# Pool engine's row-sum halving tree: one two-slot buffer halved in place, with its ordering across units and batches

A Trainium2 kernel in raw Bass, reviewed for correctness before it was run.

## The reference

~~~python
import numpy as np
import jax
import jax.numpy as jnp
def _softmax(x, axis=-1):
    return jax.nn.softmax(x, axis=axis)
def _gelu(x):
    return jax.nn.gelu(x, approximate=True)
def _silu(x):
    return jax.nn.silu(x)
def _sigmoid(x):
    return jax.nn.sigmoid(x)
def _layernorm(x, axis=-1, eps=1e-05):
    m = jnp.mean(x, axis=axis, keepdims=True)
    v = jnp.var(x, axis=axis, keepdims=True)
    return (x - m) / jnp.sqrt(v + eps)
def _scatter_add(tgt, idx, src, axis=0):
    return tgt.at[idx].add(src)
def _segment_sum(src, seg, n):
    return jax.ops.segment_sum(src, seg, n)
kernel_name = 'mk_adj_preln_d1_adj_r2_a94aad'
def setup_inputs(seed: int=0):
    np.random.seed(seed)
    _w = jnp.asarray
    def _rec_inputs():
        import jax
        import jax.numpy as jnp
        _gk = jax.random.key(seed)
        x = 7.22e-05 + 1 * jax.random.normal(jax.random.fold_in(_gk, 1), (8, 1024, 512), jnp.float32)
        _a = jax.random.bernoulli(jax.random.fold_in(_gk, 2), 0.015625, (8, 1024, 1024))
        _a = jnp.logical_or(_a, jnp.swapaxes(_a, -1, -2))
        _a = jnp.logical_or(_a, jnp.eye(1024, dtype=bool))
        _af = _a.astype(jnp.float32)
        _af = _af * jax.random.uniform(jax.random.fold_in(_gk, 3), (8, 1024, 1024), jnp.float32, 0.05, 4.42607)
        adj = _af
        return (x, adj)
    x, adj = _rec_inputs()
    def _L0_gnn_setup():
        import jax, jax.numpy as jnp
        import numpy as np
        NUM_HEADS = 16
        key = jax.random.key(seed)
        ks = jax.random.split(key, 7)
        B, N, D = (16, 256, 512)
        return {'x': jax.random.normal(ks[0], (B, N, D), dtype=jnp.float32), 'spatial_encoding': jax.random.normal(ks[1], (B, N, N), dtype=jnp.float32), 'edge_encoding': jax.random.normal(ks[2], (B, N, N), dtype=jnp.float32), 'Wq': jax.random.normal(ks[3], (D, D), dtype=jnp.float32) * D ** (-0.5), 'Wk': jax.random.normal(ks[4], (D, D), dtype=jnp.float32) * D ** (-0.5), 'Wv': jax.random.normal(ks[5], (D, D), dtype=jnp.float32) * D ** (-0.5), 'Wo': jax.random.normal(ks[6], (D, D), dtype=jnp.float32) * D ** (-0.5)}
    _L0_gnn_all = _L0_gnn_setup()
    _L0_gnn_in = {k: v for k, v in _L0_gnn_all.items() if k in ('Wq', 'Wk', 'Wv', 'Wo')}
    del _L0_gnn_all
    return {'x': x, 'adj': adj, 'L0_gnn_Wq': _L0_gnn_in['Wq'], 'L0_gnn_Wk': _L0_gnn_in['Wk'], 'L0_gnn_Wv': _L0_gnn_in['Wv'], 'L0_gnn_Wo': _L0_gnn_in['Wo']}
def reference(x, adj, L0_gnn_Wq, L0_gnn_Wk, L0_gnn_Wv, L0_gnn_Wo):
    import jax
    import jax.numpy as jnp
    def _L0_gnn_ref(x, spatial_encoding, edge_encoding, Wq, Wk, Wv, Wo):
        import jax, jax.numpy as jnp
        import numpy as np
        NUM_HEADS = 16
        B, N, D = x.shape
        H = NUM_HEADS
        hd = D // H
        scale = D ** (-0.5)
        def split_heads(t):
            return t.reshape(B, N, H, hd).transpose(0, 2, 1, 3)
        q = split_heads(x @ Wq.T)
        k = split_heads(x @ Wk.T)
        v = split_heads(x @ Wv.T)
        bias = (spatial_encoding + edge_encoding)[:, None]
        a = jnp.einsum('bhnd,bhmd->bhnm', q, k) * scale + bias
        row_nonzero = jnp.any(a != 0, axis=-1, keepdims=True)
        a = jnp.where(row_nonzero, a, -jnp.inf)
        p = jax.nn.softmax(a, axis=-1)
        p = jnp.where(jnp.isnan(p), 0.0, p)
        o = jnp.einsum('bhnm,bhmd->bhnd', p, v)
        o = o.transpose(0, 2, 1, 3).reshape(B, N, D)
        return o @ Wo.T
    h = jnp.maximum(_layernorm(x, axis=-1), 0.0)
    x = x + _L0_gnn_ref(h, adj, adj, L0_gnn_Wq, L0_gnn_Wk, L0_gnn_Wv, L0_gnn_Wo)
    return x
_drawn_inputs = setup_inputs
def setup_inputs(seed=0):
    import zlib
    import numpy as np
    out = dict(_drawn_inputs(seed))
    spreads = {}
    factors = {'L0_gnn_Wq': 3.331, 'L0_gnn_Wk': 3.282}
    for name, (base, spread) in spreads.items():
        noise = np.random.default_rng([zlib.crc32(name.encode()), seed]).standard_normal(out[name].shape)
        drawn = base * np.exp(spread * noise) if base else spread * noise
        out[name] = jnp.asarray(drawn.astype(out[name].dtype))
    for name, factor in factors.items():
        out[name] = (out[name] * factor).astype(out[name].dtype)
    return out
~~~

## The kernel before

This version failed with a data race:

~~~text
RaceCondition: Single-core race (core 0)
WRITE(tree2) without proper synchronization with prior op READ(tree2) which is Pool instruction #107, but this WRITE is only synchronized with Pool instructions through #106.
Prior Instruction I-1348 :  PL TensorTensor wait:S[tree_second_step]>=R[Pool_tmp_1337] out=[dt.float32@leaf_set:[[1024, 128], [1, 128]]] in=[dt.float32@tree2_set:[[256, 128], [1, 128]], dt.float32@tree2_set+128:[[256, 128], [1, 128]]] op=AluOpType.add  update:S[leaf_ready]++1
Current Instruction I-1350 :  PL TensorTensor wait:S[scores_read_by_gpsimd]>=R[Pool_tmp_1343] out=[dt.float32@tree2_set:[[256, 128], [1, 256]]] in=[dt.float32@tree1_set+512:[[1024, 128], [1, 256]], dt.float32@tree1_set+768:[[1024, 128], [1, 256]]] op=AluOpType.add  update:S[tree_second_step]++1
~~~

~~~python
from contextlib import ExitStack
import numpy as np
import concourse.bass as bass
from concourse import mybir
ALU = mybir.AluOpType
ACT = mybir.ActivationFunctionType
AX = mybir.AxisListType
F32 = mybir.dt.float32
F32R = mybir.dt.float32r
I32 = mybir.dt.int32
P = 128
B, N, D, HEADS = 8, 1024, 512, 16
HD = D // HEADS
HPG = P // HD
G = HEADS // HPG
NT = N // P
MC = N // P
DC = D // P
HALF = N // 2
UPG = NT * HPG
U = G * UPG
PAIR = 2 * HPG
NP = U // PAIR
LEAF = 128
EPS = 1e-5
NEWTON = 3
RSQRT_BITS = float(0x5F3759DF)
QSCALE = float(D) ** -0.5 / 2.0
HI, LO = 0, 1
PRODUCTS = ((HI, HI), (HI, LO), (LO, HI))
PROJECT_QK = (("k", 0), ("k", 1), ("q", 0), ("q", 1))
PROJECT_V = (("v", 0), ("vt", 0), ("v", 1), ("vt", 1))
SIDE = [(1 + 2 * s, kind, 0, i) for s, (kind, i) in enumerate(PROJECT_V)]
SIDE += [(g * UPG + s, kind, g + 1, i) for g in range(G - 1)
         for s, (kind, i) in zip((9, 13, 17, 21, 23, 25, 27, 29), PROJECT_QK + PROJECT_V)]
LAST = (G - 1) * UPG
SIDE += [(LAST + 2 * t + 1, "ln", G, t) for t in range(NT)]
SIDE += [(LAST + s, kind, G, i) for s, kind, i in (
    (17, "k", 0), (18, "out", 0), (19, "out", 1), (22, "k", 1), (25, "out", 2), (26, "q", 0),
    (27, "out", 3), (30, "q", 1), (31, "out", 4))]
SIDE += [(U, "out", G, i) for i in (5, 6, 7)]
LEAD = 2
SIDE += [(PAIR * (n + 1), "r", 0, n) for n in range(NP)]
SIDE.sort(key=lambda s: (s[0], s[1] != "r"))
assert all(sum(s[0] == u for s in SIDE) <= 1 for u in range(U))
FIRST = [(0, "ln", 0, t) for t in range(NT)] + [(0, kind, 0, i) for kind, i in PROJECT_QK]
SPLIT = ("k", "q", "ln")
N_SIDE, N_FIRST = len(SIDE), len(FIRST)
N_SPLIT = sum(s[1] in SPLIT for s in SIDE)
N_FIRST_SPLIT = sum(s[1] in SPLIT for s in FIRST)
STACKS = 4 * HPG
def at_slot(slot):
    for n, (at, kind, g, i) in enumerate(SIDE):
        if at == slot:
            yield n, sum(t[1] in SPLIT for t in SIDE[:n]), kind, g, i
def first_pieces():
    for n, (_, kind, g, i) in enumerate(FIRST):
        yield n, sum(t[1] in SPLIT for t in FIRST[:n]), kind, g, i
def beside_product(u):
    return u > 0 and u % PAIR == 0
def scores_in(u):
    if beside_product(u):
        return [u + LEAD, u + LEAD + 1]
    return [] if beside_product(u - 1) else [u + LEAD]
def number(kind, g, i):
    return next(n for n, s in enumerate(SIDE) if s[1:] == (kind, g, i))
def unit(u):
    g, s = divmod(u, UPG)
    return g, s // HPG, s % HPG
WEIGHTS = ("k", "q", "v")
def weight_load(kind, g):
    return len(WEIGHTS) * g + WEIGHTS.index(kind)
def adj_attention_block(nc, x, adj, wq, wk, wv, wo, y):
    with ExitStack() as ctx:
        def sb(name, shape, dt=F32):
            return ctx.enter_context(nc.sbuf_tensor(name, shape, dt))
        def sem(name):
            return ctx.enter_context(nc.semaphore(name))
        w_split = nc.dram_tensor("w_split", [3, G, P, 2 * DC * P], F32, kind="Internal").ap()
        o_split = nc.dram_tensor("o_split", [2, G, P, N], F32, kind="Internal").ap()
        ident = sb("ident", [P, P])
        hT = [sb("hT_hi", [P, DC, N], F32R), sb("hT_lo", [P, DC, N], F32R)]
        w_proj = sb("w_proj", [P, 2, 2, DC, P], F32R)
        w_out = sb("w_out", [P, 2, DC, D], F32R)
        qf = sb("qf", [P, 2, HALF], F32R)
        kf = sb("kf", [P, 2, HALF], F32R)
        vTh = sb("vTh", [P, HALF])
        q_stack = sb("q_stack", [P, HPG, N], F32R)
        k_stack = sb("k_stack", [P, 2, HPG, N], F32R)
        v_sb = sb("v_sb", [P, 2, MC, P])
        adj_sb = sb("adj_sb", [P, 2, N])
        neg_a = sb("neg_a", [P, 2, N])
        prob = sb("prob", [P, 2, N])
        probT = sb("probT", [P, HPG, MC, 2 * P])
        x_ln = sb("x_ln", [P, 2, D])
        x_res = sb("x_res", [P, 2, D])
        o_norm = sb("o_norm", [P, 2 * P])
        o_hl = sb("o_hl", [P, 2, 2 * P], F32R)
        o_in = sb("o_in", [P, 2, 2, G, P], F32R)
        tree1 = sb("tree1", [P, 2, 512])
        tree2 = sb("tree2", [P, 256])
        leaf = sb("leaf", [P, PAIR, LEAF])
        neg_max = sb("neg_max", [P, 2, PAIR])
        neg_sum = sb("neg_sum", [P, PAIR])
        nonzero = sb("nonzero", [P, PAIR])
        rec_sum = sb("rec_sum", [P, PAIR])
        rec = sb("rec", [P, PAIR])
        row_sum = sb("row_sum", [P, 2, PAIR])
        rec_rep = sb("rec_rep", [P, 2, HPG, HD])
        row_stats = sb("row_stats", [P, 11])
        bn, mean_var = row_stats[:, 0:6], row_stats[:, 6:8]
        var_eps, rstd, newton = row_stats[:, 8:9], row_stats[:, 9:10], row_stats[:, 10:11]
        ps = ctx.enter_context(nc.psum_tensor("ps", [P, 8, HALF], F32))
        side = ps[:, 7, :]
        heads_out = ps[:, 6, 0:2 * P]
        s_apart = sem("waits_carried_apart")
        s_zero, s_ident = sem("ident_zeroed"), sem("ident_ready")
        s_wload = [sem(f"weights_loaded_{i}") for i in range(4)]
        s_wt, s_whi, s_wlo = sem("weights_turned"), sem("weights_hi"), sem("weights_lo")
        s_wst = sem("weights_stored")
        s_adj = [sem("adj_loaded_0"), sem("adj_loaded_1")]
        s_x = [sem("x_ln_loaded_0"), sem("x_ln_loaded_1")]
        s_xr = [sem("x_res_loaded_0"), sem("x_res_loaded_1")]
        s_wp = [sem("w_proj_loaded_0"), sem("w_proj_loaded_1")]
        s_oin = [sem("o_in_loaded_0"), sem("o_in_loaded_1")]
        s_kst = sem("k_stacked")
        s_qst = [sem("q_stacked_0"), sem("q_stacked_1")]
        s_qk, s_max, s_exp = sem("scores_ready"), sem("max_ready"), sem("probs_ready")
        s_tree1, s_leaf = sem("scores_read_by_gpsimd"), sem("leaf_ready")
        s_tree2, s_leafsum = sem("tree_second_step"), sem("leaves_summed")
        s_turn = sem("probs_turned")
        s_copy = [sem("first_half_copied"), sem("second_half_copied")]
        s_rr, s_rstep = sem("rec_rep_ready"), sem("rec_step")
        s_pv1, s_pv = sem("first_chunks_read"), sem("heads_ready")
        s_norm, s_ohi, s_olo = sem("o_norm_ready"), sem("o_hi_ready"), sem("o_lo_ready")
        s_ost = sem("o_stored")
        s_piece, s_hi, s_evac = sem("piece_ready"), sem("piece_hi"), sem("piece_evacuated")
        s_bn, s_mv, s_ve, s_guess = sem("bn_ready"), sem("mean_var_ready"), sem("var_eps_ready"), sem("rstd_guessed")
        s_newton, s_xn = sem("newton_step"), sem("xn_ready")
        s_y = [sem("y_stored_0"), sem("y_stored_1")]
        w_dram = (wk, wq, wv, wo)
        w_stage = [hT[0][:].rearrange("p c (h e) -> p (c h) e", h=2), hT[1][:].rearrange("p c (h e) -> p (c h) e", h=2),
                   k_stack[:, 0].rearrange("p c (h e) -> p (c h) e", h=2), w_out[:].rearrange("p s c e -> p (s c) e")]
        w_raw = probT[:].rearrange("p h c n -> p (h c n)").rearrange("p (w o d) -> p w o d", w=4, o=DC)
        block = ctx.enter_context(nc.Block())
        def pieces_before(b):
            return 0 if b is None else N_FIRST + b * N_SIDE
        def splits_before(b):
            return 0 if b is None else N_FIRST_SPLIT + b * N_SPLIT
        def groups_before(b):
            return 0 if b is None else b * G
        def norms_before(b):
            return 0 if b is None else NT + b * NT
        def apart(eng):
            eng.sem_inc(s_apart, 1)
        @block.sync
        def _(sp):
            def load_weights(load):
                g, which = divmod(load, len(WEIGHTS))
                sp.dma_start(w_proj[:, load % 2].rearrange("p s c e -> p (s c e)").bitcast(F32),
                             w_split[which, g % G]).then_inc(s_wp[load % 2], 16)
            def stack(kind, g, half):
                cols = slice(half * HALF, (half + 1) * HALF)
                for h in range(HPG):
                    dims = slice(h * HD, (h + 1) * HD)
                    for r in range(4):
                        rows = slice(r * HD, (r + 1) * HD)
                        if kind == "k":
                            sp.dma_start(k_stack[rows, g % 2, h, cols].bitcast(F32),
                                         kf[dims, r % 2, :].bitcast(F32)).then_inc(s_kst, 16)
                        else:
                            sp.dma_start(q_stack[rows, h, cols].bitcast(F32),
                                         qf[dims, r // 2, :].bitcast(F32)).then_inc(s_qst[half], 16)
            def load_x(b, t):
                sp.dma_start(x_ln[:, t % 2, :], x[b, t * P:(t + 1) * P, :]).then_inc(s_x[t % 2], 16)
            def load_adj(b, t):
                sp.dma_start(adj_sb[:, t % 2, :], adj[b, t * P:(t + 1) * P, :]).then_inc(s_adj[t % 2], 16)
            def store_heads(b, n):
                cols = slice((n % 4) * 2 * P, (n % 4 + 1) * 2 * P)
                sp.wait_ge(s_ohi, b * NP + n + 1)
                apart(sp)
                sp.wait_ge(s_olo, b * NP + n + 1)
                apart(sp)
                sp.dma_start(o_split[:, n // 4, :, cols].rearrange("s p n -> p s n"),
                             o_hl[:].bitcast(F32)).then_inc(s_ost, 16)
            def load_out_inputs(b, t):
                rows = slice(t * P, (t + 1) * P)
                if t >= 2:
                    sp.wait_ge(s_y[t % 2], 16 * (b * (NT // 2) + t // 2))
                    apart(sp)
                sp.dma_start(x_res[:, t % 2, :], x[b, rows, :]).then_inc(s_xr[t % 2], 16)
                sp.wait_ge(s_ost, 16 * (b * NP + (G - 1) * 4 + t // 2 + 1))
                apart(sp)
                for part in (HI, LO):
                    sp.dma_start(o_in[:, t % 2, part].bitcast(F32), o_split[part, :, :, rows].rearrange("g p n -> p g n")
                                 ).then_inc(s_oin[t % 2], 16)
            def after_piece(b, xb, n, kind, g, i):
                done = pieces_before(b) + n + 1
                if kind == "ln" and i + 2 < NT:
                    sp.wait_ge(s_piece, done)
                    apart(sp)
                    load_x(xb, i + 2)
                if kind == "k" or (kind == "q" and (i == 0 or b is None)):
                    if b is not None and kind == "q":
                        sp.wait_ge(s_qk, b * U + (g - 1) * UPG + UPG // 2)
                        apart(sp)
                    sp.wait_ge(s_evac, done)
                    apart(sp)
                    stack(kind, g, i)
                if kind in WEIGHTS and i == 1:
                    sp.wait_ge(s_piece, done)
                    apart(sp)
                    load_weights(weight_load(kind, g) + 2)
                if kind == "out":
                    sp.wait_ge(s_evac, done)
                    apart(sp)
                    sp.dma_start(y[b, i * P:(i + 1) * P, :], x_res[:, i % 2, :]).then_inc(s_y[i % 2], 16)
            for i, w in enumerate(w_dram):
                sp.dma_start(w_raw[:, i], w.rearrange("(o p) d -> p o d", p=P)).then_inc(s_wload[i], 16)
            load_x(0, 0)
            load_x(0, 1)
            load_adj(0, 0)
            for i in range(len(WEIGHTS)):
                sp.wait_ge(s_whi, DC * (i + 1))
                sp.wait_ge(s_wlo, DC * (i + 1))
                for g in range(G):
                    sp.dma_start(w_split[i, g].rearrange("p (s e) -> p s e", e=P),
                                 w_stage[i][:, :, g * P:(g + 1) * P].bitcast(F32)).then_inc(s_wst, 16)
            sp.wait_ge(s_wst, 16 * len(WEIGHTS) * G)
            load_weights(0)
            load_weights(1)
            for n, _, kind, g, i in first_pieces():
                after_piece(None, 0, n, kind, g, i)
            with sp.Fori(0, B) as b:
                nb = (b + 1) % B
                for u in range(U):
                    g, s = divmod(u, UPG)
                    if s % HPG == 0:
                        t = u // HPG + 1
                        if u:
                            sp.wait_ge(s_max, b * U + u)
                            apart(sp)
                        load_adj(b if t < NT * G else nb, t % NT)
                    if u > 0:
                        for n, _, kind, pg, i in at_slot(u - 1):
                            after_piece(b, nb, n, kind, pg, i)
                    if s == UPG - 1:
                        sp.wait_ge(s_qk, b * U + (g + 1) * UPG)
                        apart(sp)
                        sp.wait_ge(s_evac, pieces_before(b) + number("q", g + 1, 1) + 1)
                        apart(sp)
                        stack("q", g + 1, 1)
                    if u >= PAIR + 3 and (u - 3) % PAIR == 0:
                        store_heads(b, (u - 3) // PAIR - 1)
                    if u in (LAST - 4, LAST - 3):
                        load_x(nb, u - LAST + 4)
                    for t, at in ((0, 13), (1, 13), (2, 21), (3, 21), (4, 29), (5, 29)):
                        if u == LAST + at:
                            load_out_inputs(b, t)
                for n, _, kind, pg, i in at_slot(U - 1):
                    after_piece(b, nb, n, kind, pg, i)
                store_heads(b, NP - 1)
                load_out_inputs(b, NT - 2)
                for n, _, kind, pg, i in at_slot(U):
                    after_piece(b, nb, n, kind, pg, i)
                    if kind == "out" and i == NT - 3:
                        load_out_inputs(b, NT - 1)
                for i in range(2):
                    sp.wait_ge(s_y[i], 16 * (b * (NT // 2) + NT // 2))
                    apart(sp)
            for i in range(2):
                sp.wait_ge(s_y[i], 16 * B * NT // 2)
                apart(sp)
                sp.wait_ge(s_wp[i], 16 * (B * G * len(WEIGHTS) // 2 + 2))
                apart(sp)
            sp.wait_ge(s_adj[0], 16 * (B * G * NT // 2 + 1))
            apart(sp)
        @block.gpsimd
        def _(pool):
            def rstd_of(k):
                pool.wait_ge(s_guess, k + 1)
                for step in range(NEWTON):
                    done = (k * NEWTON + step) * 4
                    pool.tensor_tensor(newton[:], rstd[:], rstd[:], ALU.mult).then_inc(s_newton, 1)
                    pool.wait_ge(s_newton, done + 1)
                    pool.tensor_tensor(newton[:], newton[:], var_eps[:], ALU.mult).then_inc(s_newton, 1)
                    pool.wait_ge(s_newton, done + 2)
                    apart(pool)
                    pool.tensor_scalar(newton[:], newton[:], -0.5, 1.5, ALU.mult, ALU.add).then_inc(s_newton, 1)
                    pool.wait_ge(s_newton, done + 3)
                    pool.tensor_tensor(rstd[:], rstd[:], newton[:], ALU.mult).then_inc(s_newton, 1)
                    if step + 1 < NEWTON:
                        pool.wait_ge(s_newton, done + 4)
            def halve_first(b, u):
                pool.wait_ge(s_max, b * U + u + 1)
                pool.tensor_tensor(tree1[:, u % 2, :], neg_a[:, u % 2, 0:512], neg_a[:, u % 2, 512:1024],
                                   ALU.add).then_inc(s_tree1, 1)
            def halve_second(b, u):
                pool.wait_ge(s_tree1, b * U + u + 1)
                pool.tensor_tensor(tree2[:], tree1[:, u % 2, 0:256], tree1[:, u % 2, 256:512],
                                   ALU.add).then_inc(s_tree2, 1)
            def halve_last(b, u):
                pool.wait_ge(s_tree2, b * U + u + 1)
                if u >= PAIR and u % PAIR == 0:
                    pool.wait_ge(s_leafsum, b * NP + u // PAIR)
                pool.tensor_tensor(leaf[:, u % PAIR, :], tree2[:, 0:128], tree2[:, 128:256],
                                   ALU.add).then_inc(s_leaf, 1)
            pool.memset(ident[:], 0.0).then_inc(s_zero, 1)
            pool.wait_ge(s_zero, 1)
            pool.affine_select(out=ident[:], in_=ident[:], compare_op=ALU.not_equal, fill=1.0, base=0,
                               pattern=[[-1, P]], channel_multiplier=1).then_inc(s_ident, 1)
            for t in range(NT):
                rstd_of(t)
            with pool.Fori(0, B) as b:
                for u in range(U):
                    halve_first(b, u)
                    if u:
                        halve_last(b, u - 1)
                    halve_second(b, u)
                    if u >= LAST and (u - LAST) % 2 == 0 and (u - LAST) // 2 < NT:
                        rstd_of(norms_before(b) + (u - LAST) // 2)
                halve_last(b, U - 1)
        @block.tensor
        def _(pe):
            def scores(b, u):
                g, t, h = unit(u)
                if u >= 2:
                    pe.wait_ge(s_max, b * U + u - 1)
                if u % UPG == 0:
                    pe.wait_ge(s_kst, 16 * 2 * STACKS * (b * G + g + 1))
                    pe.wait_ge(s_qst[0], 16 * STACKS * (b * G + g + 1))
                if u % UPG == UPG // 2:
                    pe.wait_ge(s_qst[1], 16 * STACKS * (b * G + g + 1))
                for half in range(2):
                    mm = pe.matmul(ps[:, 2 * (u % 2) + half, :], q_stack[:, h, t * P:(t + 1) * P],
                                   k_stack[:, g % 2, h, half * HALF:(half + 1) * HALF], start=True, stop=True)
                mm.then_inc(s_qk, 1)
            def turn_probs(b, u):
                pe.wait_ge(s_exp, b * U + u + 1)
                for half in range(2):
                    if u:
                        pe.wait_ge(s_copy[half], b * U + u)
                    for c in range(4):
                        mm = pe.transpose(ps[:, 4 + half, c * P:(c + 1) * P],
                                          prob[:, u % 2, (4 * half + c) * P:(4 * half + c + 1) * P], ident[:])
                    mm.then_inc(s_turn, 1)
            def times_v(b, n):
                g = n // 4
                if n:
                    pe.wait_ge(s_norm, b * NP + n)
                pe.wait_ge(s_copy[0], b * U + PAIR * (n + 1))
                pe.wait_ge(s_copy[1], b * U + PAIR * (n + 1))
                pe.wait_ge(s_evac, pieces_before(b) + number("vt", g, 1) + 1)
                for c in range(MC):
                    for h in range(HPG):
                        mm = pe.matmul(ps[h * HD:(h + 1) * HD, 6, 0:2 * P], v_sb[:, g % 2, c, h * HD:(h + 1) * HD],
                                       probT[:, h, c, :], start=(c == 0), stop=(c == MC - 1))
                    if c == MC // 2 - 1:
                        mm.then_inc(s_pv1, 1)
                mm.then_inc(s_pv, 1)
            def piece(b, n, kind, g, i):
                if n or b is not None:
                    pe.wait_ge(s_evac, pieces_before(b) + n)
                if kind in WEIGHTS:
                    load = weight_load(kind, g)
                    if i == 0:
                        loads = 0 if b is None else b * (G * len(WEIGHTS) // 2)
                        pe.wait_ge(s_wp[load % 2], 16 * (loads + load // 2 + 1))
                    for k, (c, (pw, ph)) in enumerate((c, p) for c in range(DC) for p in PRODUCTS):
                        mm = pe.matmul(side, w_proj[:, load % 2, pw, c, :], hT[ph][:, c, i * HALF:(i + 1) * HALF],
                                       start=(k == 0), stop=(k == DC * len(PRODUCTS) - 1))
                elif kind == "vt":
                    for c in range(4):
                        mm = pe.transpose(side[:, c * P:(c + 1) * P], vTh[:, c * P:(c + 1) * P], ident[:])
                elif kind == "ln":
                    pe.wait_ge(s_xn, norms_before(b) + i + 1)
                    for c in range(DC):
                        mm = pe.transpose(side[:, c * P:(c + 1) * P], x_ln[:, i % 2, c * P:(c + 1) * P], ident[:])
                elif kind == "r":
                    pe.wait_ge(s_rr, b * NP + i + 1)
                    for j in range(2):
                        mm = pe.transpose(side[:, j * P:(j + 1) * P],
                                          rec_rep[:, j].rearrange("p h d -> p (h d)"), ident[:])
                else:
                    pe.wait_ge(s_oin[i % 2], 32 * (b * (NT // 2) + i // 2 + 1))
                    for k, (c, (po, pw)) in enumerate((c, p) for c in range(G) for p in PRODUCTS):
                        mm = pe.matmul(side, o_in[:, i % 2, po, c, :], w_out[:, pw, c, :],
                                       start=(k == 0), stop=(k == G * len(PRODUCTS) - 1))
                mm.then_inc(s_piece, 1)
            pe.wait_ge(s_ident, 1)
            for k in range(4 * DC):
                w, ic = divmod(k, DC)
                if ic == 0:
                    pe.wait_ge(s_wload[w], 16)
                if k >= 4:
                    pe.wait_ge(s_wlo, k - 3)
                for oc in range(DC):
                    mm = pe.transpose(ps[:, k % 4, oc * P:(oc + 1) * P],
                                      w_raw[:, w, oc, ic * P:(ic + 1) * P], ident[:])
                mm.then_inc(s_wt, 1)
            pe.wait_ge(s_wlo, 4 * DC)
            for n, _, kind, g, i in first_pieces():
                piece(None, n, kind, g, i)
            for u in range(LEAD):
                scores(0, u)
            with pe.Fori(0, B) as b:
                for u in range(U):
                    for ahead in scores_in(u)[:1]:
                        scores(b, ahead)
                    turn_probs(b, u)
                    for ahead in scores_in(u)[1:]:
                        scores(b, ahead)
                    if beside_product(u):
                        times_v(b, u // PAIR - 1)
                    for n, _, kind, g, i in at_slot(u):
                        piece(b, n, kind, g, i)
                times_v(b, NP - 1)
                for n, _, kind, g, i in at_slot(U):
                    piece(b, n, kind, g, i)
        @block.scalar
        def _(act):
            def probs(b, u):
                n = u // PAIR
                act.wait_ge(s_max, b * U + u + 1)
                if u >= 2:
                    act.wait_ge(s_turn, (b * U + u - 1) * 2)
                act.activation(prob[:, u % 2, :], neg_a[:, u % 2, :], ACT.Exp,
                               bias=neg_max[:, n % 2, u % PAIR:u % PAIR + 1], scale=-1.0,
                               accum_out=row_sum[:, n % 2, u % PAIR:u % PAIR + 1]).then_inc(s_exp, 1)
            def copy_turned(b, u):
                _, t, h = unit(u)
                act.wait_ge(s_turn, (b * U + u) * 2 + 1)
                if u >= PAIR:
                    act.wait_ge(s_pv1, b * NP + u // PAIR)
                act.copy(probT[:, h, 0:4, (t % 2) * P:(t % 2 + 1) * P],
                         ps[:, 4, :].rearrange("p (c n) -> p c n", n=P)).then_inc(s_copy[0], 1)
            def split_hi(b, n, m, kind, g, i):
                if kind not in SPLIT:
                    return
                act.wait_ge(s_piece, pieces_before(b) + n + 1)
                if kind == "k":
                    if b is not None or i:
                        act.wait_ge(s_kst, 16 * STACKS * (groups_before(b) * 2 + 2 * g + i))
                    act.copy(kf[:, HI, :], side).then_inc(s_hi, 1)
                elif kind == "q":
                    if b is not None or i:
                        act.wait_ge(s_qst[1 - i], 16 * STACKS * (groups_before(b) + g + i))
                    act.mul(qf[:, HI, :], side, QSCALE).then_inc(s_hi, 1)
                else:
                    act.activation(hT[HI][:, :, i * P:(i + 1) * P], side.rearrange("p (c n) -> p c n", n=P),
                                   ACT.Relu).then_inc(s_hi, 1)
            def heads_hi(b, n):
                act.wait_ge(s_norm, b * NP + n + 1)
                if n:
                    act.wait_ge(s_ost, 16 * (b * NP + n))
                act.copy(o_hl[:, HI, :], o_norm[:]).then_inc(s_ohi, 1)
            for k in range(4 * DC):
                w, ic = divmod(k, DC)
                act.wait_ge(s_wt, k + 1)
                act.copy(w_stage[w][:, HI * DC + ic, :], ps[:, k % 4, :]).then_inc(s_whi, 1)
            act.wait_ge(s_wst, 16 * len(WEIGHTS) * G)
            for n, m, kind, g, i in first_pieces():
                split_hi(None, n, m, kind, g, i)
            probs(0, 0)
            with act.Fori(0, B) as b:
                for u in range(U):
                    if not beside_product(u - 1):
                        probs(b, u + 1)
                    if u:
                        for n, m, kind, g, i in at_slot(u - 1):
                            split_hi(b, n, m, kind, g, i)
                    if beside_product(u):
                        probs(b, u + 2)
                    copy_turned(b, u)
                    if u > PAIR and u % PAIR == 1:
                        heads_hi(b, u // PAIR - 1)
                heads_hi(b, NP - 1)
                for n, m, kind, g, i in at_slot(U):
                    split_hi(b, n, m, kind, g, i)
        @block.vector
        def _(dve):
            def bias_and_max(b, u):
                _, t, _ = unit(u)
                n = u // PAIR
                tile = u // HPG
                dve.wait_ge(s_qk, b * U + u + 1)
                if u % HPG == 0:
                    dve.wait_ge(s_adj[tile % 2], 16 * (b * (G * NT // 2) + tile // 2 + 1))
                if u >= 2:
                    dve.wait_ge(s_exp, b * U + u - 1)
                    dve.wait_ge(s_tree1, b * U + u - 1)
                apart(dve)
                dve.tensor_tensor_reduce(
                    neg_a[:, u % 2, :], ps[:, 2 * (u % 2):2 * (u % 2) + 2, :].rearrange("p h m -> p (h m)"),
                    adj_sb[:, tile % 2, :], -2.0, 3.0e38, ALU.add, ALU.min,
                    neg_max[:, n % 2, u % PAIR:u % PAIR + 1]).then_inc(s_max, 1)
            def copy_turned(b, u):
                _, t, h = unit(u)
                dve.wait_ge(s_turn, (b * U + u) * 2 + 2)
                if u >= PAIR:
                    dve.wait_ge(s_pv, b * NP + u // PAIR)
                dve.tensor_copy(probT[:, h, 4:8, (t % 2) * P:(t % 2 + 1) * P],
                                ps[:, 5, :].rearrange("p (c n) -> p c n", n=P)).then_inc(s_copy[1], 1)
            def reciprocals(b, n):
                steps = (b * NP + n) * 4
                dve.wait_ge(s_leaf, b * U + PAIR * (n + 1))
                dve.wait_ge(s_exp, b * U + PAIR * (n + 1))
                dve.tensor_reduce(neg_sum[:], leaf[:], AX.X, ALU.add).then_inc(s_leafsum, 1)
                dve.reciprocal(rec_sum[:], row_sum[:, n % 2]).then_inc(s_rstep, 1)
                dve.tensor_scalar(nonzero[:], neg_max[:, n % 2], 0.0, None, ALU.not_equal).then_inc(s_rstep, 1)
                dve.wait_ge(s_leafsum, b * NP + n + 1)
                dve.wait_ge(s_rstep, steps + 2)
                dve.scalar_tensor_tensor(nonzero[:], neg_sum[:], 0.0, nonzero[:], ALU.not_equal, ALU.max
                                         ).then_inc(s_rstep, 1)
                dve.wait_ge(s_rstep, steps + 3)
                dve.tensor_tensor(rec[:], nonzero[:], rec_sum[:], ALU.mult).then_inc(s_rstep, 1)
                dve.wait_ge(s_rstep, steps + 4)
                dve.tensor_copy(rec_rep[:].rearrange("p j h d -> p (j h) d"),
                                rec[:].unsqueeze(2).to_broadcast([P, PAIR, HD])).then_inc(s_rr, 1)
            def tile_stats(b, t):
                k = norms_before(b) + t
                loads = (t // 2 + 1) if b is None else (b * (NT // 2) + NT // 2 + t // 2 + 1)
                dve.wait_ge(s_x[t % 2], 16 * loads)
                dve.bn_stats(bn[:], x_ln[:, t % 2, :]).then_inc(s_bn, 1)
                dve.wait_ge(s_bn, k + 1)
                apart(dve)
                dve.bn_aggr(mean_var[:], bn[:]).then_inc(s_mv, 1)
                dve.wait_ge(s_mv, k + 1)
                dve.tensor_scalar(var_eps[:], mean_var[:, 1:2], EPS, None, ALU.add).then_inc(s_ve, 1)
                dve.wait_ge(s_ve, k + 1)
                dve.tensor_scalar(rstd[:].bitcast(I32), var_eps[:].bitcast(I32), -0.5, RSQRT_BITS,
                                  ALU.mult, ALU.add).then_inc(s_guess, 1)
            def tile_norm(b, t):
                k = norms_before(b) + t
                dve.wait_ge(s_newton, (k + 1) * NEWTON * 4)
                dve.tensor_scalar(x_ln[:, t % 2, :], x_ln[:, t % 2, :], mean_var[:, 0:1], rstd[:, 0:1],
                                  ALU.subtract, ALU.mult).then_inc(s_xn, 1)
            def evacuate(b, n, m, kind, g, i):
                dve.wait_ge(s_piece, pieces_before(b) + n + 1)
                if kind in SPLIT:
                    dve.wait_ge(s_hi, splits_before(b) + m + 1)
                side_c = side.rearrange("p (c n) -> p c n", n=P)
                if kind == "k":
                    op = dve.scalar_tensor_tensor(kf[:, LO, :], side, 1.0, kf[:, HI, :].bitcast(F32),
                                                  ALU.mult, ALU.subtract)
                elif kind == "q":
                    op = dve.scalar_tensor_tensor(qf[:, LO, :], side, QSCALE, qf[:, HI, :].bitcast(F32),
                                                  ALU.mult, ALU.subtract)
                elif kind == "ln":
                    rows = slice(i * P, (i + 1) * P)
                    op = dve.scalar_tensor_tensor(hT[LO][:, :, rows], side_c, 0.0, hT[HI][:, :, rows].bitcast(F32),
                                                  ALU.max, ALU.subtract)
                elif kind == "v":
                    op = dve.tensor_copy(vTh[:], side)
                elif kind == "vt":
                    op = dve.tensor_copy(v_sb[:, g % 2, 4 * i:4 * i + 4, :], side_c)
                elif kind == "r":
                    op = dve.tensor_copy(o_norm[:], side[:, 0:2 * P])
                else:
                    dve.wait_ge(s_xr[i % 2], 16 * (b * (NT // 2) + i // 2 + 1))
                    op = dve.tensor_tensor(x_res[:, i % 2, :], side, x_res[:, i % 2, :], ALU.add)
                op.then_inc(s_evac, 1)
                if kind == "r":
                    dve.wait_ge(s_pv, b * NP + i + 1)
                    dve.wait_ge(s_evac, pieces_before(b) + n + 1)
                    dve.tensor_tensor(o_norm[:], heads_out, o_norm[:], ALU.mult).then_inc(s_norm, 1)
            def heads_lo(b, n):
                dve.wait_ge(s_ohi, b * NP + n + 1)
                dve.tensor_tensor(o_hl[:, LO, :], o_norm[:], o_hl[:, HI, :].bitcast(F32), ALU.subtract
                                  ).then_inc(s_olo, 1)
            for k in range(4 * DC):
                w, ic = divmod(k, DC)
                dve.wait_ge(s_whi, k + 1)
                dve.scalar_tensor_tensor(w_stage[w][:, LO * DC + ic, :], ps[:, k % 4, :], 1.0,
                                         w_stage[w][:, HI * DC + ic, :].bitcast(F32),
                                         ALU.mult, ALU.subtract).then_inc(s_wlo, 1)
            dve.wait_ge(s_wst, 16 * len(WEIGHTS) * G)
            for n, m, kind, g, i in first_pieces():
                if kind == "ln":
                    tile_stats(None, i)
                    tile_norm(None, i)
                evacuate(None, n, m, kind, g, i)
            for u in range(LEAD):
                bias_and_max(0, u)
            with dve.Fori(0, B) as b:
                for u in range(U):
                    for ahead in scores_in(u)[:1]:
                        bias_and_max(b, ahead)
                    if u % PAIR == 2 and u > PAIR:
                        heads_lo(b, u // PAIR - 1)
                    if u:
                        for n, m, kind, g, i in at_slot(u - 1):
                            evacuate(b, n, m, kind, g, i)
                    if u > LAST and (u - LAST) % 2 and (u - LAST) // 2 < NT:
                        tile_norm(b, (u - LAST) // 2)
                    if beside_product(u):
                        reciprocals(b, u // PAIR - 1)
                    for ahead in scores_in(u)[1:]:
                        bias_and_max(b, ahead)
                    copy_turned(b, u)
                    if u >= LAST and (u - LAST) % 2 == 0 and (u - LAST) // 2 < NT:
                        tile_stats(b, (u - LAST) // 2)
                reciprocals(b, NP - 1)
                for n, m, kind, g, i in at_slot(U - 1):
                    evacuate(b, n, m, kind, g, i)
                for n, m, kind, g, i in at_slot(U):
                    evacuate(b, n, m, kind, g, i)
                    if kind == "r":
                        heads_lo(b, NP - 1)
_INS = ["x", "adj", "L0_gnn_Wq", "L0_gnn_Wk", "L0_gnn_Wv", "L0_gnn_Wo"]
def kernel(**inputs):
    import concourse.bacc as bacc
    from concourse.bass_utils import run_bass_kernel_spmd
    nc = bacc.Bacc("TRN2", target_bir_lowering=False, num_devices=1)
    arrays, args = {}, []
    for name in _INS:
        a = np.ascontiguousarray(inputs[name])
        arrays[f"in_{name}"] = a
        args.append(nc.dram_tensor(f"in_{name}", a.shape, mybir.dt.from_np(a.dtype), kind="ExternalInput").ap())
    out = nc.dram_tensor("out_y", (B, N, D), F32, kind="ExternalOutput").ap()
    adj_attention_block(nc, *args, out)
    r = run_bass_kernel_spmd(nc, [arrays], core_ids=[0])
    return r.results[0]["out_y"]
~~~

## The change

The Pool engine sums each 1024-wide score row down to 128 partial sums, in three halvings interleaved between neighbouring units. The separate `tree2` scratch is dropped: the second halving is written back into the lower half of the unit's own slot of `tree`, so the last halving of unit u-1 and the second halving of unit u use different slots. A wait on `s_leaf` in `halve_first` keeps a slot from being refilled before the unit two earlier has been fully reduced. This removes the reported conflict on `tree2` and saves some SBUF.

~~~diff
--- before.py
+++ after.py
@@ -96,10 +96,9 @@
         x_res = sb("x_res", [P, 2, D])
         o_norm = sb("o_norm", [P, 2 * P])
         o_hl = sb("o_hl", [P, 2, 2 * P], F32R)
         o_in = sb("o_in", [P, 2, 2, G, P], F32R)
-        tree1 = sb("tree1", [P, 2, 512])
-        tree2 = sb("tree2", [P, 256])
+        tree = sb("tree", [P, 2, 512])
         leaf = sb("leaf", [P, PAIR, LEAF])
         neg_max = sb("neg_max", [P, 2, PAIR])
         neg_sum = sb("neg_sum", [P, PAIR])
         nonzero = sb("nonzero", [P, PAIR])
@@ -292,19 +291,21 @@
                     if step + 1 < NEWTON:
                         pool.wait_ge(s_newton, done + 4)
             def halve_first(b, u):
                 pool.wait_ge(s_max, b * U + u + 1)
-                pool.tensor_tensor(tree1[:, u % 2, :], neg_a[:, u % 2, 0:512], neg_a[:, u % 2, 512:1024],
+                if u >= 2:
+                    pool.wait_ge(s_leaf, b * U + u - 1)
+                pool.tensor_tensor(tree[:, u % 2, :], neg_a[:, u % 2, 0:512], neg_a[:, u % 2, 512:1024],
                                    ALU.add).then_inc(s_tree1, 1)
             def halve_second(b, u):
                 pool.wait_ge(s_tree1, b * U + u + 1)
-                pool.tensor_tensor(tree2[:], tree1[:, u % 2, 0:256], tree1[:, u % 2, 256:512],
+                pool.tensor_tensor(tree[:, u % 2, 0:256], tree[:, u % 2, 0:256], tree[:, u % 2, 256:512],
                                    ALU.add).then_inc(s_tree2, 1)
             def halve_last(b, u):
                 pool.wait_ge(s_tree2, b * U + u + 1)
                 if u >= PAIR and u % PAIR == 0:
                     pool.wait_ge(s_leafsum, b * NP + u // PAIR)
-                pool.tensor_tensor(leaf[:, u % PAIR, :], tree2[:, 0:128], tree2[:, 128:256],
+                pool.tensor_tensor(leaf[:, u % PAIR, :], tree[:, u % 2, 0:128], tree[:, u % 2, 128:256],
                                    ALU.add).then_inc(s_leaf, 1)
             pool.memset(ident[:], 0.0).then_inc(s_zero, 1)
             pool.wait_ge(s_zero, 1)
             pool.affine_select(out=ident[:], in_=ident[:], compare_op=ALU.not_equal, fill=1.0, base=0,
~~~

## The check

The check is the build for the chip, then a run in the instruction-level simulator with its race detector on. The run must end, and the outputs must be finite and agree with the reference within bounds. The ways it can end:

A. it passes
B. a data race: two accesses to the same memory (SBUF, PSUM or DRAM) that nothing orders, a PSUM bank conflict among them
C. a semaphore race: a wait that different increments can meet, or an increment or clear that is not ordered with a wait and can change what the wait sees
D. deadlock or hang: instructions wait on each other for ever, whether the build finds the cycle, the simulator stops, or the run times out
E. NaN or inf turns up in an output or on the way
F. wrong values: finite, but they differ from the reference by more than the check allows
G. a read of memory that was never written or still holds another tile's data, or an access out of bounds
H. the build refuses the kernel: no space, an operand or instruction that the hardware rules do not allow, or a check of the builder such as low-precision accumulation
I. the chip stops the program with an error

## The review, before the run

Sizes: U = 128, PAIR = 8, NP = 16, LEAD = 2, B = 8. The old failure came at unit 1 of batch 0, so nothing later has been exercised by that run. Its message shows how same-engine work is judged: a Pool instruction is ordered only behind Pool work reached through a wait or an explicit drain, and reaching instruction k covers everything before k.

**tree, inside a batch.** Pool's order is first(u), last(u-1), second(u). second(u) writes slot u%2 and last(u-1) reads the other slot, so the reported pair no longer overlaps. first(u) refills the slot last(u-2) read; `pool.wait_ge(s_leaf, b * U + u - 1)` is met exactly when last(u-2) finishes. The in-place add reads and writes 0:256 at equal indices. Safe.

**tree, across batches.** first(b,0) has no leaf wait. However, last(b-1,127) waited on `s_tree2`, raised by second(127), which follows last(126). first(b,1) comes after second(b,0), whose `s_tree1` wait reaches first(b,0), which follows last(b-1,127). Both are ordered.

**Deadlock.** The new wait names an earlier instruction in Pool's own stream. At step 8, `reciprocals(0)` needs last(7), which needs only first(8) and second(7) before it. last(8) then waits on `s_leafsum`, which that call raises. No cycle.

**neg_a.** `bias_and_max` waits on `s_tree1` and `s_exp` for unit u-2. Safe.

**leaf, inside a batch.** last(u) overwrites column u%8. At u = 8, 16, ... it waits on `s_leafsum`, so the previous pair's `dve.tensor_reduce(neg_sum[:], leaf[:], AX.X, ALU.add)` has finished. Safe.

**leaf, across batches: least trust.** The guard is `if u >= PAIR and u % PAIR == 0`, so last(b,0) never waits on `s_leafsum`. For b ≥ 1 it writes `leaf[:, 0, :]`, which `reciprocals(b-1, 15)` reads.

Pool's waits before that write are `s_max >= b*U+1`, `s_tree1`, `s_max >= b*U+2` and `s_tree2`. The two `s_max` values come from units 128 and 129 of the previous trip. `scores_in(126)` is [128] and `scores_in(127)` is [129], so DVE issues both inside its u loop, before the trailing `reciprocals(b, NP - 1)`.

The first later increment is unit 2 of the new trip. Only first(b,2) waits for that, and it follows last(b,0) in Pool's stream. The latest `s_guess` wait is at unit 110. In the other direction, DVE's `s_leaf >= b*U` reaches only last(b-1,127).

Neither access is therefore ordered behind the other. The `Fori` loops are per engine with cumulative counts, and no line places a barrier at the trip boundary. Had LEAD been 1, first(b,1) would have carried the order; with 2 it does not.

**Other trip boundaries.** `prob[1]` is covered by `heads_hi(15)` through `s_norm`. `probT` is covered by PE order behind `s_turn`. `heads_out` is covered by the `s_evac` waits of the out pieces. Adjacency slot 1 is covered by `store_heads(15)`. `x_res`, `o_in` and `o_split` are covered by the closing `s_y` waits.

**Semaphores.** Shared DMA counters (`s_kst`, `s_qst`, `s_oin`, `s_wp`, `s_adj`) are waited on at full totals, with the next batch of transfers issued only after the consumer. `s_apart` is never waited on.

**PSUM.** Scores use banks 0–3, turns 4–5, products 6 and side pieces 7; writers wait for readers. The four head groups in bank 6 start in different quadrants.

**Build, shapes, numerics.** SBUF shrinks and the operand shapes are unchanged. Two register waits before a Pool `tensor_tensor` already existed in `halve_last`. The sum feeds only the nonzero test, so its grouping is harmless.

Chances: A 0.12, B 0.78, C 0.02, D 0.02, E 0.01, F 0.02, G 0.01, H 0.02, I 0.00.

Forecast: B

## The result

The version deadlocked.

~~~text
DeadlockException: Deadlock detected!
simulate(): machine quiescent with 14 timeline(s) still parked — deadlock:
  core 0 I-10687: parked on SemWait { wait: SyncWait { sync_type: semaphore, id: 127, ant_name: Some("scores_read_by_gpsimd"), wait_mode: sem_ge_reg, wait_value: None, wait_reg: Some("DVE_tmp_10641") }, receive_overhead_ns: 11 }
  core 0 I-11620: parked on DeviceAcquire { device: Engine { engine: Pool, component: WAIT_STAGE }, role: OTHER, parts: DeviceParts { mask: 65535, mode: 0 } }
  core 0 I-2246: parked on SemWait { wait: SyncWait { sync_type: semaphore, id: 148, ant_name: Some("rstd_guessed"), wait_mode: sem_ge_reg, wait_value: None, wait_reg: Some("Pool_tmp_2243") }, receive_overhead_ns: 35 }
  core 0 I-5756: parked on DeviceAcquire { device: Engine { engine: PE, component: WAIT_STAGE }, role: OTHER, parts: DeviceParts { mask: 65535, mode: 0 } }
  core 0 I-5756: parked on SemWait { wait: SyncWait { sync_type: semaphore, id: 133, ant_name: Some("second_half_copied"), wait_mode: sem_ge_reg, wait_value: None, wait_reg: Some("PE_tmp_5684") }, receive_overhead_ns: 29 }
  core 0 I-5757: parked on DeviceAcquire { device: Engine { engine: PE, component: WAIT_STAGE }, role: OTHER, parts: DeviceParts { mask: 65535, mode: 0 } }
  core 0 I-5758: parked on DeviceAcquire { device: Engine { engine: PE, component: WAIT_STAGE }, role: OTHER, parts: DeviceParts { mask: 65535, mode: 0 } }
  core 0 I-5759: parked on DeviceAcquire { device: Engine { engine: PE, component: WAIT_STAGE }, role: OTHER, parts: DeviceParts { mask: 65535, mode: 0 } }
  core 0 I-5761: parked on DeviceAcquire { device: Engine { engine: PE, component: WAIT_STAGE }, role: OTHER, parts: DeviceParts { mask: 65535, mode: 0 } }
  core 0 I-724: parked on SemWait { wait: SyncWait { sync_type: semaphore, id: 142, ant_name: Some("piece_ready"), wait_mode: sem_ge_reg, wait_value: None, wait_reg: Some("SP_tmp_721") }, receive_overhead_ns: 0 }
  core 0 I-8136: parked on SemWait { wait: SyncWait { sync_type: semaphore, id: 138, ant_name: Some("o_norm_ready"), wait_mode: sem_ge_reg, wait_value: None, wait_reg: Some("Activation_tmp_8125") }, receive_overhead_ns: 4 }
  Core 0: DVE waits for PL, PL waits for DVE.
  The program has branches, so an instruction said to be still to come may never run.
  Core 0: DVE is stuck at I-10687 (EventSemaphore, just before kernel.py:494): scores_read_by_gpsimd (Sem127) is 97 and must be >= 98. PL I-1340 (TensorTensor, kernel.py:297) adds 1 on each pass of its loop, and PL is stuck in that loop at I-2246; 127 more instructions would add to it.
[cut]
~~~

## The repair

A later version passed the same check. Against the failing version:

~~~diff
--- before.py
+++ after.py
@@ -302,10 +302,11 @@
                                    ALU.add).then_inc(s_tree2, 1)
             def halve_last(b, u):
                 pool.wait_ge(s_tree2, b * U + u + 1)
-                if u >= PAIR and u % PAIR == 0:
-                    pool.wait_ge(s_leafsum, b * NP + u // PAIR)
+                if u % PAIR == 0:
+                    pool.wait_ge(s_leafsum, b * NP + u // PAIR + 1)
                 pool.tensor_tensor(leaf[:, u % PAIR, :], tree[:, u % 2, 0:128], tree[:, u % 2, 128:256],
                                    ALU.add).then_inc(s_leaf, 1)
+            pool.sem_inc(s_leafsum, 1)
             pool.memset(ident[:], 0.0).then_inc(s_zero, 1)
             pool.wait_ge(s_zero, 1)
             pool.affine_select(out=ident[:], in_=ident[:], compare_op=ALU.not_equal, fill=1.0, base=0,
@@ -509,7 +510,7 @@
                 dve.tensor_reduce(neg_sum[:], leaf[:], AX.X, ALU.add).then_inc(s_leafsum, 1)
                 dve.reciprocal(rec_sum[:], row_sum[:, n % 2]).then_inc(s_rstep, 1)
                 dve.tensor_scalar(nonzero[:], neg_max[:, n % 2], 0.0, None, ALU.not_equal).then_inc(s_rstep, 1)
-                dve.wait_ge(s_leafsum, b * NP + n + 1)
+                dve.wait_ge(s_leafsum, b * NP + n + 2)
                 dve.wait_ge(s_rstep, steps + 2)
                 dve.scalar_tensor_tensor(nonzero[:], neg_sum[:], 0.0, nonzero[:], ALU.not_equal, ALU.max
                                          ).then_inc(s_rstep, 1)
@@ -596,11 +597,11 @@
                         tile_norm(b, (u - LAST) // 2)
                     if beside_product(u):
                         reciprocals(b, u // PAIR - 1)
+                    if u >= LAST and (u - LAST) % 2 == 0 and (u - LAST) // 2 < NT:
+                        tile_stats(b, (u - LAST) // 2)
                     for ahead in scores_in(u)[1:]:
                         bias_and_max(b, ahead)
                     copy_turned(b, u)
-                    if u >= LAST and (u - LAST) % 2 == 0 and (u - LAST) // 2 < NT:
-                        tile_stats(b, (u - LAST) // 2)
                 reciprocals(b, NP - 1)
                 for n, m, kind, g, i in at_slot(U - 1):
                     evacuate(b, n, m, kind, g, i)
~~~

## Which parts matter

Each of these was run through the same check:

- the repair without its part at lines 512 to 512 (from `dve.wait_ge(s_leafsum, b * NP + n + 1)`) of the failing version: passed the check
- only the part of the repair at lines 599 to 599 (from `for ahead in scores_in(u)[1:]:`) of the failing version: failed with a data race ("RaceCondition: Single-core race (core 0) / READ(row_stats) without proper synchronization with prior op WRITE(row_stats) which is DVE instruction #503, but this READ is only synchronized with DVE instructions through #499. / Prior Instruction I-10716 : DVE BNStats wait:S[x_ln_loaded_0]>=R[DVE_tmp_10686] out=[dt.float32@row_stats_set:[[11, 128], [1, 6]]] in=[dt.float32@x_ln_set:[[1024, 128], [1, 512]]]  update:S[bn_ready]++1")
- the repair without its part at lines 602 to 603 (from `if u >= LAST and (u - LAST) % 2 == 0 and (u - LAST) // 2 < NT:`) of the failing version: failed with a data race ("RaceCondition: Single-core race (core 0) / READ(row_stats) without proper synchronization with prior op WRITE(row_stats) which is DVE instruction #503, but this READ is only synchronized with DVE instructions through #499. / Prior Instruction I-10720 : DVE BNStats wait:S[x_ln_loaded_0]>=R[DVE_tmp_10690] out=[dt.float32@row_stats_set:[[11, 128], [1, 6]]] in=[dt.float32@x_ln_set:[[1024, 128], [1, 512]]]  update:S[bn_ready]++1")
- only the part of the repair at lines 305 to 309 (from `if u >= PAIR and u % PAIR == 0:`) of the failing version: deadlocked, as before
- only the part of the repair at lines 512 to 512 (from `dve.wait_ge(s_leafsum, b * NP + n + 1)`) of the failing version: deadlocked, as before
- only the part of the repair at lines 602 to 603 (from `if u >= LAST and (u - LAST) % 2 == 0 and (u - LAST) // 2 < NT:`) of the failing version: deadlocked, as before

## Why

**The fault.** DVE and Pool issue two dependent pieces of work in opposite orders at unit 96 of the first trip. The waits and the call order involved were not touched by the change. The earlier race ended the run at unit 1, before this point.

LAST = 96, and 96 is also a multiple of PAIR = 8, so `beside_product(96)` holds and `scores_in(96)` is [98, 99].

DVE's order at u = 96 is:
1. `bias_and_max(98)`
2. the pieces of slot 95 (there are none)
3. `reciprocals(11)`
4. `bias_and_max(99)`
5. `copy_turned(96)`
6. `tile_stats(b, 0)`, whose last instruction raises `s_guess`

Pool's order is `halve_first(96)`, `halve_last(95)`, `halve_second(96)`, `rstd_of(8)`, and only then, at u = 97, `halve_first(97)`.

**The arithmetic.** `halve_first` has run for units 0 to 96, so `s_tree1` is 97. `bias_and_max(99)` executes `dve.wait_ge(s_tree1, b * U + u - 1)`, which asks for 98. That increment belongs to `halve_first(97)`, which sits behind `rstd_of(8)` in Pool's stream.

`rstd_of(8)` executes `pool.wait_ge(s_guess, k + 1)`, which asks for 9. The prologue gave 8. The ninth comes from `tile_stats(b, 0)`, which sits behind `bias_and_max(99)` in DVE's stream. This matches the tool's "97 and must be >= 98" and Pool parked on `rstd_guessed`.

The other engines can be stalled downstream. For example, PE's wait on `second_half_copied` fits `turn_probs(97)`, which needs `copy_turned(96)`.

By the same count u = 104 has the same cycle (`bias_and_max(107)` against `rstd_of(12)`). The other slots that call `rstd_of`, the even ones up to 110, have no second look-ahead score, and slots 112 and 120, which have one, call no `rstd_of`, so none of these has this cycle.

**What removes it.** The repair moves `tile_stats` ahead of `for ahead in scores_in(u)[1:]:`. The ninth `s_guess` increment then no longer depends on unit 97, Pool proceeds to `halve_first(97)`, and `s_tree1` reaches 98. This cures the cycle.

The move needs both halves. Adding the early call without deleting the late one ended in a race on `row_stats` instead of the deadlock. The statistics are then taken twice per tile, so `s_bn` runs ahead of `dve.wait_ge(s_bn, k + 1)`. The exact numbers #499 and #503 are not counted out here. Deleting the late call alone deadlocked, since nothing in the loop would then raise `s_guess`.

**What does not.** The `s_leafsum` part at lines 305 to 309 deadlocked alone, so it does not break this cycle. By the code it orders `halve_last(b, 0)` behind the reduce of `leaf` in the previous trip's `reciprocals(b-1, 15)`.

The check does not need the changed wait at line 512. The repair without it passed, and by the code `s_rstep` at steps + 2 already follows the reduce in DVE order. Alone it would, by count, ask for 2 at unit 8 with only 1 available. The printed result says "deadlocked, as before" and does not name the place.

**Not settled.** The move alone, without lines 305 to 309, was not run. So whether the cross-trip overwrite of `leaf` is a race that the checker would report is unknown. The failing run stopped in the first trip, before that overwrite could happen.

## On a chip

A chip would hang as well: each of the two engines runs its own stream and waits for an increment that stands later in the other's. This rests on the code's order and on the Trainium skill's "Debugging Trainium Hangs", which lists unsatisfiable semaphore waits among the causes of a kernel hang; no chip run is shown.

## The review in hindsight

The review missed the deadlock and gave it 0.02. Its deadlock paragraph covers only "The new wait names an earlier instruction in Pool's own stream" and the `s_leafsum` handshake at step 8, then says "No cycle." That assumed the unchanged handshakes were sound, although the review had itself noted that nothing after unit 1 had been exercised.

It touched both halves of the cycle without joining them. "`bias_and_max` waits on `s_tree1` and `s_exp` for unit u-2. Safe." treats the wait only as protection of `neg_a`. "The latest `s_guess` wait is at unit 110" uses that wait only to rule out an ordering.

Listing DVE and Pool side by side at u = 96 would have shown it. There `scores_in(u)[1:]` holds unit 99, `tile_stats` is the last line of the slot, and `rstd_of` stands before the next `halve_first`.

The argument about `leaf` across trips may still be sound. The run ended in the first trip, and the later version strengthens exactly that guard, but no run shows a race there. It could not be the first failure, because the cycle at unit 96 comes before any trip boundary.

## What to carry to other kernels

When a change removes an early failure, check all the code behind it, including unchanged lines, because the earlier run never reached them. For each pair of engines that wait on each other in both directions, write both instruction orders side by side at the special slots, especially where two schedules coincide, as the look-ahead of two and the statistics did at unit 96. A wait proved sufficient for a buffer must also be checked for whether its producer can be reached. When a producer is moved to break a cycle, delete the old copy too, since a doubled increment lets its waits pass early.
